# A change to a kernel

A Trainium2 kernel in Tile. Each change is traced through the code before it is run; then its result is given, and at the end why.

## The inputs

From the reference program:

~~~python
kernel_name = 'mk_prb_d2_jaxref_r8_03e24e'
~~~

The reference program's inputs, by name, type and shape:

~~~text
L0_attn_x: float32 [8, 256, 128]
L0_attn_Wq: float32 [128, 128]
L0_attn_bq: float32 [128]
L0_attn_Wk: float32 [128, 128]
L0_attn_bk: float32 [128]
L0_attn_Wv: float32 [128, 128]
L0_attn_bv: float32 [128]
L0_attn_Wo: float32 [128, 128]
L0_attn_bo: float32 [128]
L0_ffn_gate_w: float32 [8, 128]
L0_ffn_experts_gate_up: float32 [8, 352, 128]
L0_ffn_experts_down: float32 [8, 128, 176]
L0_ffn_shared_gate_w: float32 [352, 128]
L0_ffn_shared_up_w: float32 [352, 128]
L0_ffn_shared_down_w: float32 [128, 352]
L0_ffn_shared_expert_gate_w: float32 [1, 128]
L1_attn_Wq: float32 [128, 1024]
L1_attn_bq: float32 [1024]
L1_attn_Wkv: float32 [128, 256]
L1_attn_bkv: float32 [256]
L1_attn_Wo: float32 [1024, 128]
L1_ffn_wg_red: float32 [16, 128]
L1_ffn_wg: float32 [8, 16]
L1_ffn_w1: float32 [8, 128, 512]
L1_ffn_b1: float32 [8, 512]
L1_ffn_w2: float32 [8, 512, 128]
L1_ffn_b2: float32 [8, 128]
~~~

## The kernel

This version passes the check below. Parts that the changes do not touch are left out, as marked.

~~~python
import math
from contextlib import ExitStack
import concourse.bass as bass
import concourse.tile as tile
from concourse import mybir
from concourse.bass import ds, ts
from concourse.masks import make_causal_mask, make_identity, make_upper_triangular
from concourse._compat import with_exitstack
F32 = mybir.dt.float32
I32 = mybir.dt.int32
AF = mybir.ActivationFunctionType
ALU = mybir.AluOpType
AX = mybir.AxisListType
P = 128
B, S, E = 8, 256, 128
NT = B * S
NTILE = NT // P
BLK = 512
NBLK = NT // BLK
TPB = BLK // P
H0, D0 = 16, 8
NG = 4
ROW = 32
NE = 8
IC = 88
NE0 = NE + 2
H1 = 8
FF1 = 512
NFT = FF1 // P
SH = 352
CH = (128, 128, 96)
GRP = 4
NS0 = 2 * NTILE + NE - 1
NS1 = NTILE + NE - 1
RING0 = 9
YT = 8
GIVE = 8
TILES = 40
SHARED = TILES + NS0 * 5 // 4 + 3
BACK = SHARED + 2
COMBINE = BACK + 6
NORM1 = (COMBINE + 7, COMBINE + 13, COMBINE + 19)
PROJECT1 = COMBINE + 13
EPS_LN = 1e-5
EPS_WG = 1e-4
MASKED = -3.0e38
@with_exitstack
def two_layer_kernel(
    ctx: ExitStack,
    tc: tile.TileContext,
    x: bass.AP,
    wq0: bass.AP,
    wk0: bass.AP,
    wvg0: bass.AP,
    wo0: bass.AP,
    qb0: bass.AP,
    kb0: bass.AP,
    bv0: bass.AP,
    bo0: bass.AP,
    gu0: bass.AP,
    dn0: bass.AP,
    wq1: bass.AP,
    bq1: bass.AP,
    wk1: bass.AP,
    wv1: bass.AP,
    bk1: bass.AP,
    bv1: bass.AP,
    wo1: bass.AP,
    wg_red: bass.AP,
    wg: bass.AP,
    w1: bass.AP,
    b1: bass.AP,
    w2: bass.AP,
    b2: bass.AP,
    pe: bass.AP,
    out: bass.AP,
):
    nc = tc.nc
    const = ctx.enter_context(tc.tile_pool(name="const", bufs=1))
    wp = ctx.enter_context(tc.tile_pool(name="weights", bufs=1))
    work = ctx.enter_context(tc.tile_pool(name="work", bufs=2))
    small = ctx.enter_context(tc.tile_pool(name="small", bufs=3))
    big = ctx.enter_context(tc.tile_pool(name="big", bufs=2, space=bass.MemoryType.PSUM))
    one = ctx.enter_context(tc.tile_pool(name="one", bufs=3, space=bass.MemoryType.PSUM))
    def big_tile(name):
        return big.tile([P, 1024], F32, tag="big", name=name)
    def bank(name):
        return one.tile([P, 512], F32, tag="bank", name=name)
    def held(name):
        return one.tile([P, 512], F32, tag="held", name=name, bufs=1)
    def seq(ins):
        return tc.keep_in_program_order(ins)
    def ctile(shape, name, pool=const):
        return pool.tile(shape, F32, tag=name, name=name)
    acc = ctile([P, NTILE, E], "acc")
    x_t = x.rearrange("(t p) c -> p t c", p=P)
    out_t = out.rearrange("(t p) c -> p t c", p=P)
    for blk in range(NBLK):
        nc.sync.dma_start(acc[:, ts(blk, TPB), :], x_t[:, ts(blk, TPB), :])
    wq0_s = ctile([P, E], "wq0_s", wp)
    wk0_s = ctile([P, E], "wk0_s", wp)
    wvg0_s = ctile([P, E + NE + 1], "wvg0_s", wp)
    nc.scalar.dma_start(wq0_s, wq0)
    nc.scalar.dma_start(wk0_s, wk0)
    nc.scalar.dma_start(wvg0_s, wvg0)
    ident = ctile([P, P], "ident")
    make_identity(nc, ident)
    minus_half = ctile([P, TPB], "minus_half")
    nc.gpsimd.memset(minus_half, -0.5)
    mx = [ctile([P, 2, P], f"mx{i}") for i in range(2)]
# ... lines 111 to 132 left out
        at = D0 * ((g + 1) % NG)
# ... lines 134 to 142 left out
    gu0_s = wp.tile([P, RING0, 4, IC], F32, tag="up", name="gu0_s")
    dn0_s = wp.tile([IC, RING0, 2, E], F32, tag="down", name="dn0_s")
    shu_s = ctile([P, 2, SH], "shu_s", wp)
    shd_s = ctile([P, len(CH), E], "shd_s", wp)
    wq1_s = ctile([P, H1, P], "wq1_s", wp)
    wk1_s = ctile([P, P], "wk1_s", wp)
# ... lines 149 to 159 left out
    def output_loads():
        wo0_v = wo0.rearrange("(g j d) c -> j g d c", g=NG, d=D0)
        for j in range(4):
            nc.sync.dma_start(wo0_s[ds(ROW * j, ROW), :], wo0_v[j])
        bv0_v = bv0.rearrange("(g j d x) -> j g d x", g=NG, d=D0, x=1)
        for j in range(4):
            nc.sync.dma_start(bv0_s[ds(ROW * j, ROW), :], bv0_v[j])
        nc.sync.dma_start(bo0_s, bo0.partition_broadcast(P))
# ... lines 168 to 187 left out
        nc.sync.dma_start(wvg1_s[:, :P], wv1)
        nc.sync.dma_start(wo1_s, wo1.rearrange("(h d) c -> d h c", d=P))
    SC1 = 1.0 / math.sqrt(P)
    def l1_scale():
        pairs = [(wq1_s, wq1_s), (bq1_s, bq1_s), (peq_s[:, :P], pe_s[:, :P])]
        for n in range(P // ROW):
            pairs.append((peq_s[:, ds(P + ROW * n, ROW)], pe_s[:, ds(S - ROW * (n + 1), ROW)]))
        for dst, src in pairs:
            seq(nc.gpsimd.tensor_scalar_mul(dst, src, SC1))
    tri = ctile([P, P], "tri")
    starts = ctile([P, NE, NTILE], "starts")
    steps = ctile([P, NTILE], "steps")
    lane = ctile([P, P], "lane")
    count = lane[:, :NS0]
    zeros = ctile([P, E], "zeros")
    spare = ctile([P, 1], "spare")
    masks = [ctile([P, P], f"mask{t}") for t in range(2)]
    reverse = ctile([P, P], "reverse")
    VW = D0 + 1
    va_flat = const.tile([P, NTILE * H0 * VW + ROW - VW], F32, tag="va", name="va")
    va = va_flat[:, : NTILE * H0 * VW].rearrange("p (t h d) -> p t h d", t=NTILE, h=H0)
    def more_constants():
        seq(nc.gpsimd.memset(mx[1], 0.0))
        seq(nc.gpsimd.memset(va_flat[:, NTILE * H0 * VW :], 0.0))
        seq(nc.gpsimd.memset(va[:, :, :, D0 : D0 + 1].rearrange("p t h x -> p t (h x)"), 1.0))
        make_upper_triangular(nc, tri, 1.0, diag=False)
        seq(nc.gpsimd.memset(starts, 1.0))
        seq(nc.gpsimd.memset(starts[:, :, 0:1], 0.0))
        for dst, step in ((steps, P), (lane, 1)):
            seq(nc.gpsimd.iota(
                dst,
                [[step, dst.shape[1]]],
                base=0,
                channel_multiplier=0,
                allow_small_or_imprecise_dtypes=True,
            ))
        seq(nc.gpsimd.memset(zeros, 0.0))
        make_causal_mask(nc, masks[0], mask_val=MASKED)
        seq(nc.gpsimd.memset(masks[1], 0.0))
        for n in range(P // ROW):
            rows = masks[1][ds(ROW * n, ROW), :]
            seq(nc.gpsimd.affine_select(
                out=rows,
                in_=rows,
                compare_op=ALU.is_ge,
                fill=MASKED,
                base=P - ROW * (n + 1),
                pattern=[[-1, P]],
                channel_multiplier=1,
            ))
            seq(nc.gpsimd.tensor_copy(
                reverse[:, ds(ROW * n, ROW)], ident[:, ds(P - ROW * (n + 1), ROW)]
            ))
    dram = ctx.enter_context(tc.tile_pool(name="dram", bufs=1, space=bass.MemoryType.DRAM))
    xd = [dram.tile([n * P, E], F32, name=f"xd{i}") for i, n in enumerate((NS0, NS1))]
    vd = dram.tile([NT, P], F32, name="vd")
    yg = [dram.tile([n * P, E], F32, name=f"yg{i}") for i, n in enumerate((NS0, NS1))]
    wqkp = wp.tile([P, 2, 4, NG, D0], F32, tag="wqk", name="wqkp")
    wq0_p, wk0_p = (wqkp[:, n].rearrange("p j g d -> p (j g d)") for n in range(2))
    def l0_weight_order(n):
        seq(nc.vector.tensor_copy(
            wqkp[:, n], (wq0_s, wk0_s)[n].rearrange("p (g j d) -> p j g d", g=NG, d=D0)
        ))
    xT = ctile([P, B, 3 * P], "xT")
    def tokens(n):
        return xT[:, n // 2, ds(n % 2 * P, P)]
    def block(blk):
        return xT[:, ds(2 * blk, 2), :S]
    xn0 = work.tile([P, NTILE, E], F32, tag="c", name="xn0", bufs=1)
    held_tokens = [[], []]
    class Norm:
        def __init__(self, layer, blk):
            self.layer, self.blk, self.name = layer, blk, f"{layer}_{blk}"
        def moments(self):
            self.mv = small.tile([P, TPB, 2], F32, tag="ln_mv", name=f"mv_{self.name}")
            st = small.tile([P, TPB, 6], F32, tag="ln_st", name=f"st_{self.name}")
            for t in range(TPB):
                seq(nc.vector.bn_stats(st[:, t, :], acc[:, self.blk * TPB + t, :]))
            for t in range(TPB):
                seq(nc.vector.bn_aggr(self.mv[:, t, :], st[:, t, :]))
            self.rs = small.tile([P, TPB], F32, tag="ln_rs", name=f"rs_{self.name}")
            seq(nc.gpsimd.tensor_scalar_add(self.rs, self.mv[:, :, 1], EPS_LN))
            seq(nc.gpsimd.tensor_tensor(self.rs, self.rs, minus_half, ALU.pow))
        def scaled(self):
            off = small.tile([P, TPB], F32, tag="ln_off", name=f"off_{self.name}")
            seq(nc.vector.scalar_tensor_tensor(
                off, self.mv[:, :, 0], -1.0, self.rs, ALU.mult, ALU.mult
            ))
            if self.layer:
                self.xn = work.tile([P, TPB, E], F32, tag="xn", name=f"xn_{self.name}", bufs=NBLK)
            else:
                self.xn = xn0[:, ts(self.blk, TPB), :]
            for t in range(TPB):
                held_tokens[self.layer].append(self.xn[:, t, :])
            for t in range(TPB):
                seq(nc.scalar.activation(
                    self.xn[:, t, :],
                    acc[:, self.blk * TPB + t, :],
                    AF.Identity,
                    bias=off[:, t : t + 1],
                    scale=self.rs[:, t : t + 1],
                ))
        def turned(self):
            ps = bank(f"lnT_{self.name}")
            for t in range(TPB):
                seq(nc.tensor.transpose(ps[:, ts(t, P)], self.xn[:, t, :], ident))
            seq(nc.scalar.copy(block(self.blk), ps.rearrange("p (b s) -> p b s", b=2)))
            if self.layer:
                ps = bank(f"lnR_{self.name}")
                for t in range(2):
                    seq(nc.tensor.matmul(
                        ps[:, ts(t, P)],
                        lhsT=self.xn[:, 2 * t + 1, :],
                        rhs=reverse,
                        start=True,
                        stop=True,
                    ))
                seq(nc.scalar.copy(
                    xT[:, ds(2 * self.blk, 2), S:],
                    ps[:, :S].rearrange("p (b s) -> p b s", b=2),
                ))
    def softmax8(lg, nm, n):
        m = small.tile([P, n], F32, tag="r_m", name=f"r_m_{nm}")
        seq(nc.vector.tensor_reduce(m, lg, AX.X, ALU.max))
        d = small.tile([P, n, NE], F32, tag="r_d", name=f"r_d_{nm}", bufs=2)
        seq(nc.vector.tensor_tensor(d, lg, m.unsqueeze(2).to_broadcast([P, n, NE]), ALU.subtract))
        seq(nc.scalar.activation(d, d, AF.Exp))
        yield
        s = small.tile([P, n], F32, tag="r_s", name=f"r_s_{nm}")
        seq(nc.vector.tensor_reduce(s, d, AX.X, ALU.add))
        r = small.tile([P, n], F32, tag="r_r", name=f"r_r_{nm}")
        seq(nc.vector.reciprocal(r, s))
        sc = small.tile([P, n, NE], F32, tag="r_sc", name=f"r_sc_{nm}", bufs=2)
        seq(nc.vector.tensor_tensor(sc, d, r.unsqueeze(2).to_broadcast([P, n, NE]), ALU.mult))
        return sc
    def first_max(sc, nm, n, oh, m):
        seq(nc.vector.tensor_reduce(m, sc, AX.X, ALU.max))
        key = small.tile([P, n, NE], F32, tag="f_key", name=f"f_key_{nm}", bufs=2)
        seq(nc.vector.tensor_tensor(key, sc, m.unsqueeze(2).to_broadcast([P, n, NE]), ALU.is_equal))
        upto = small.tile([P, n, NE], F32, tag="f_upto", name=f"f_upto_{nm}", bufs=1)
# ... lines 328 to 338 left out
    def routing(nm, oh, n, r):
        def st(shape, name, dtype=F32):
            return small.tile(shape, dtype, tag=f"d_{name}", name=f"d_{name}_{nm}", bufs=1)
        N = NTILE * NE
        nk = oh.shape[1]
        yield
        ps = bank(f"rank_{nm}")
# ... lines 346 to 368 left out
        slot = st([P, NTILE, NE], "slot")
# ... lines 370 to 392 left out
        at = st([P, nk, NTILE, NE], "at")
# ... lines 394 to 414 left out
    def clear_slots(layer):
        n = NS1 if layer else NS0
        cleared[layer] = nc.sync.dma_start(
            xd[layer].rearrange("(p t) c -> p t c", t=n),
            zeros.unsqueeze(1).to_broadcast([P, n, E]),
        ).ins.name
    given = [[], []]
    def give(layer, tiles, r):
        pos = r.pos[:, :, tiles[0] : tiles[-1] + 1]
        idx = small.tile([P, 2, NTILE], I32, tag="give", name=f"give{layer}_{tiles[0]}")
        n, nk = len(tiles), pos.shape[1]
        seq(nc.gpsimd.tensor_copy(idx[:, :nk, :n], pos))
        for i, t in enumerate(tiles):
            for k in range(nk):
                ins = nc.gpsimd.indirect_dma_start(
                    out=xd[layer],
                    out_offset=bass.IndirectOffsetOnAxis(ap=idx[:, k, i : i + 1], axis=0),
                    in_=held_tokens[layer][t],
                    in_offset=None,
                    bounds_check=xd[layer].shape[0] - 1,
                    oob_is_err=False,
# ... lines 436 to 440 left out
                if len(given[layer]) > 1:
                    tc.add_manual_dep(ins.ins, cleared[layer], behind)
    def take(dsts, table, index):
        idx = small.tile([P, GRP], I32, tag="idx", name="idx")
        n = len(dsts)
        seq(nc.gpsimd.tensor_copy(idx[:, :n], index))
        for k, dst in enumerate(dsts):
            seq(nc.gpsimd.indirect_dma_start(
                out=dst,
                out_offset=None,
                in_=table,
                in_offset=bass.IndirectOffsetOnAxis(ap=idx[:, k : k + 1], axis=0),
# ... lines 453 to 455 left out
    def slot_tokens(layer, g, r):
        xs = work.tile([P, GRP, E], F32, tag="xs", name=f"xs{layer}_{g}")
        n = min(GRP, (NS1 if layer else NS0) - g * GRP)
        ins = nc.sync.dma_start(
            xs[:, :n, :],
            xd[layer][ds(g * GRP * P, n * P), :].rearrange("(t p) c -> p t c", p=P),
        )
        for earlier in given[layer]:
            tc.add_manual_dep(ins.ins, earlier, behind)
        return xs
    def put_results(layer, g, ys):
        n = min(GRP, (NS1 if layer else NS0) - g * GRP)
        nc.sync.dma_start(
            yg[layer][ds(g * GRP * P, n * P), :].rearrange("(t p) c -> p t c", p=P), ys[:, :n, :]
        )
    lg0 = ctile([P, NTILE, NE + 1], "lg0")
    qk = {}
    def l0_values(blk):
        for t2 in range(blk * TPB, (blk + 1) * TPB, 2):
            ps = bank(f"vg_{t2}")
            pv = ps[:, : 2 * (E + NE + 1)].rearrange("p (t c) -> p t c", t=2)
# ... lines 477 to 485 left out
    def l0_project(blk, n):
        if n == 0:
            both = work.tile([P, 2, NG, BLK], F32, tag="qk", name=f"qk0_{blk}")
            qk[blk] = (both[:, 0], both[:, 1])
        dst = qk[blk][n]
        ps = bank(f"qk0_{blk}_{n}")
# ... lines 492 to 494 left out
        if blk > 1:
            both = work.tile([P, BLK], F32, tag="xn", name=f"qk0_all_{blk}_{n}", bufs=NBLK)
# ... lines 497 to 517 left out
    def l1_shift(blk):
        seq(nc.gpsimd.tensor_tensor(
            acc[:, ts(blk, TPB), :],
            acc[:, ts(blk, TPB), :],
            bvo1_s.unsqueeze(1).to_broadcast([P, TPB, E]),
            ALU.add,
        ))
    def l1_gate_weights():
        sq = small.tile([NE, 16], F32, tag="wg_sq", name="wg_sq")
        seq(nc.vector.tensor_tensor(sq, wg_s, wg_s, ALU.mult))
        n2 = small.tile([NE, 1], F32, tag="wg_n2", name="wg_n2")
        seq(nc.vector.tensor_reduce(n2, sq, AX.X, ALU.add))
        n1 = small.tile([NE, 1], F32, tag="wg_n1", name="wg_n1")
# ... lines 531 to 533 left out
        rn = small.tile([NE, 1], F32, tag="wg_rn", name="wg_rn")
        seq(nc.vector.reciprocal(rn, n1))
        unit = small.tile([NE, 16], F32, tag="wg_u", name="wg_u")
        seq(nc.vector.tensor_scalar(unit, wg_s, rn, None, ALU.mult))
        yield
        ps = bank("wgT")
# ... lines 540 to 542 left out
        unitT = small.tile([16, NE], F32, tag="wg_uT", name="wg_uT")
# ... lines 544 to 548 left out
    def l1_value_bias():
        wsum = work.tile([P, 4, E], F32, tag="xs", name="wo1_sum")
        for n in (4, 2, 1):
            src = wsum if n < 4 else wo1_s
            seq(nc.gpsimd.tensor_tensor(
                wsum[:, :n, :], src[:, :n, :], src[:, ds(n, n), :], ALU.add
            ))
        yield
        ps = bank("bvo1")
        seq(nc.tensor.matmul(
            ps[:, :E], lhsT=bv1_s.to_broadcast([P, P]), rhs=wsum[:, 0, :], start=True, stop=True
        ))
        seq(nc.vector.tensor_copy(bvo1_s, ps[:, :E]))
    ws0 = ctile([P, NTILE], "ws0")
    wr0 = ctile([P, 2, NTILE], "wr0")
    def l0_router():
# ... lines 565 to 567 left out
        oh = small.tile([P, 2, NTILE, NE], F32, tag="f_oh", name="f_oh_l0", bufs=1)
        first_max(sc, "l0a", NTILE, oh[:, 0], wr0[:, 0])
        yield
        rest = small.tile([P, NTILE, NE], F32, tag="r_rest", name="rest", bufs=1)
        seq(nc.vector.scalar_tensor_tensor(rest, oh[:, 0], -2.0, sc, ALU.mult, ALU.add))
        first_max(rest, "l0b", NTILE, oh[:, 1], wr0[:, 1])
        slots = routing("l0", oh, NS0, r0)
        next(slots)
        yield
        next(slots)
        yield
        yield from slots
    r0 = Routing()
    def l0_weights(i):
        if i >= NS0:
            return
        e = nc.sync.value_load(r0.expert_i[0:1, i : i + 1], min_val=0, max_val=NE - 1)
        nc.sync.dma_start(gu0_s[:, i % RING0], gu0[:, ds(e, 1)].rearrange("p e c n -> p (e c) n"))
        nc.sync.dma_start(dn0_s[:, i % RING0], dn0[:, ds(e, 1)].rearrange("p e c n -> p (e c) n"))
    xs0, xg0, h0, ys0 = {}, {}, {}, {}
    def silu_times(dst, half, g, u):
        seq(nc.scalar.activation(half, g, AF.Tanh, scale=0.5))
        seq(nc.vector.scalar_tensor_tensor(half, half, 1.0, g, ALU.add, ALU.mult))
        seq(nc.vector.scalar_tensor_tensor(dst, half, 0.5, u, ALU.mult, ALU.mult))
    def l0_turn(i):
        g, t = divmod(i, GRP)
        if t == 0 and (g + 1) * GRP < NS0:
            xs0[g + 1] = slot_tokens(0, g + 1, r0)
        ps = bank(f"xg0_{i}")
        seq(nc.tensor.transpose(ps[:, :P], xs0[g][:, t, :], ident))
        xg0[i] = work.tile([P, P], F32, tag="xg0", name=f"xg0_{i}")
        seq(nc.scalar.copy(xg0[i], ps[:, :P]))
    def l0_up(i):
        ps = bank(f"u0_{i}")
        for c in range(4):
            seq(nc.tensor.matmul(
                ps[:IC, ts(c, P)],
                lhsT=gu0_s[:, i % RING0, c, :],
                rhs=xg0.get(i),
                start=True,
                stop=True,
            ))
        sg = work.tile([IC, 2 * P], F32, tag="xgT", name=f"sg0_{i}")
        h0[i] = work.tile([IC, 2, P], F32, tag="h1", name=f"h0_{i}", bufs=3)
        silu_times(
            h0[i].rearrange("p c n -> p (c n)"), sg, ps[:IC, : 2 * P], ps[:IC, 2 * P :]
        )
    def l0_down(i):
        g, t = divmod(i, GRP)
        ps = bank(f"d0_{i}")
        for c in range(2):
            seq(nc.tensor.matmul(
                ps[:, :P],
                lhsT=h0[i][:, c, :],
                rhs=dn0_s[:, i % RING0, c, :],
                start=(c == 0),
                stop=(c == 1),
            ))
        if t == 0:
            ys0[g] = work.tile([P, GRP, E], F32, tag="ys", name=f"ys0_{g}")
        seq(nc.scalar.copy(ys0[g][:, t, :], ps[:, :P]))
        l0_weights(i + RING0)
        if t == GRP - 1 or i == NS0 - 1:
            put_results(0, g, ys0[g])
    yt0 = {}
    def l0_back(t):
        yt0[t] = work.tile([P, 2, E], F32, tag="yt", name=f"yt0_{t}", bufs=YT)
        take([yt0[t][:, k, :] for k in range(2)], yg[0], r0.pos[:, :, t])
    def l0_combine(t):
        a = acc[:, t, :]
        for k in range(2):
            seq(nc.vector.scalar_tensor_tensor(
                a, yt0[t][:, k, :], wr0[:, k, t : t + 1], a, ALU.mult, ALU.add
            ))
    hs0 = {}
    def shared_up(blk, c):
        n = CH[c]
        if c == 0:
            hs0[blk] = work.tile([P, len(CH), BLK], F32, tag="c", name=f"hs_{blk}", bufs=1)
        ps = [bank(f"sh_{blk}_{c}_{k}") for k in range(2)]
        for k in range(2):
            seq(nc.tensor.matmul(
                ps[k][:n, :],
                lhsT=shu_s[:, k, ds(P * c, n)],
                rhs=block(blk),
                start=True,
                stop=True,
            ))
        sg = work.tile([P, BLK], F32, tag="xgT", name=f"sg_{blk}_{c}")
        silu_times(hs0[blk][:n, c, :], sg[:n, :], ps[0][:n, :], ps[1][:n, :])
    def shared_down(blk):
        h = hs0[blk]
        ps = bank(f"ds_{blk}")
        for t in range(TPB):
            for c, n in enumerate(CH):
                seq(nc.tensor.matmul(
                    ps[:, ts(t, P)],
                    lhsT=h[:n, c, ts(t, P)],
                    rhs=shd_s[:n, c, :],
                    start=(c == 0),
                    stop=(c == len(CH) - 1),
                ))
        for t in range(TPB):
            n = blk * TPB + t
            a = acc[:, n, :]
            seq(nc.vector.scalar_tensor_tensor(
                a, ps[:, ts(t, P)], ws0[:, n : n + 1], a, ALU.mult, ALU.add
            ))
    lg1 = ctile([P, NTILE, NE], "lg1")
    def l1_values(blk):
        v = work.tile([P, TPB, P], F32, tag="xs", name=f"v1_{blk}")
        for t2 in range(0, TPB, 2):
            ps = bank(f"vg1_{blk}_{t2}")
            pv = ps[:, : 2 * (P + NE)].rearrange("p (t c) -> p t c", t=2)
            n = blk * TPB + t2
            for t in range(2):
                seq(nc.tensor.matmul(
                    pv[:, t, :],
                    lhsT=tokens(n + t),
                    rhs=wvg1_s,
                    start=True,
                    stop=True,
                ))
            seq(nc.scalar.copy(v[:, ds(t2, 2), :], pv[:, :, :P]))
            seq(nc.scalar.copy(lg1[:, ds(n, 2), :], pv[:, :, P:]))
        nc.sync.dma_start(
            vd.rearrange("(t p) c -> p t c", p=P)[:, ts(blk, TPB), :], v
        )
    qk1 = {}
    def queries(blk):
        return xT[:, ds(2 * blk, 2), :].rearrange("p b (t c) -> p b t c", t=3)[:, :, 0:3:2, :]
    def l1_project(blk):
        qT = work.tile([P, H1, BLK], F32, tag="qk", name=f"qT1_{blk}")
        kT = work.tile([P, BLK], F32, tag="kT1", name=f"kT1_{blk}")
        qk1[blk] = (qT, kT)
        for h in range(-1, H1):
            pos = (pe_s if h < 0 else peq_s).unsqueeze(1).to_broadcast([P, 2, S])
            ps = bank(f"qk1_{blk}_{h}")
            seq(nc.tensor.matmul(
                ps,
                lhsT=wk1_s if h < 0 else wq1_s[:, h, :],
                rhs=block(blk) if h < 0 else queries(blk),
                start=True,
                stop=True,
            ))
            seq(nc.vector.scalar_tensor_tensor(
                (kT if h < 0 else qT[:, h, :]).rearrange("p (b s) -> p b s", b=2),
                ps.rearrange("p (b s) -> p b s", b=2),
                bk1_s if h < 0 else bq1_s[:, h : h + 1],
                pos,
                ALU.add,
                ALU.add,
            ))
            yield
    project1 = l1_project(0)
    routing0 = l0_router()
    plan = {}
    def at_place(n, f, *args):
        plan.setdefault(n, []).append((f, args))
    def l0_begin():
        for i in range(RING0):
            l0_weights(i)
        xs0[0] = slot_tokens(0, 0, r0)
    def l0_tile(i):
        if i > 1:
            l0_down(i - 2)
        if i < NS0:
            l0_up(i)
        if i + 1 < NS0:
            l0_turn(i + 1)
    for n in range(0, GIVE + 3, 2):
        at_place(n, lambda: next(routing0, None))
    at_place(GIVE, give, 0, range(NTILE), r0)
    at_place(TILES - 6, l0_begin)
    at_place(TILES + 20, clear_slots, 1)
    at_place(TILES - 1, l0_turn, 0)
    for i in range(NS0 + 2):
        at_place(TILES + i * 5 // 4, l0_tile, i)
    for blk in range(NBLK):
        for c in range(len(CH)):
            at_place(SHARED + 2 * (4 * blk + c), shared_up, blk, c)
        at_place(SHARED + 2 * (4 * blk + 3), shared_down, blk)
    for t in range(NTILE):
        at_place(BACK + t * 3 // 2, l0_back, t)
        at_place(COMBINE + t * 3 // 2, l0_combine, t)
    norm1 = [Norm(1, blk) for blk in range(NBLK)]
    for blk, n in enumerate(NORM1):
        at_place(n, norm1[blk].moments)
        at_place(n + 2, norm1[blk].scaled)
        at_place(n + 4, norm1[blk].turned)
    gate = l1_gate_weights()
    for n in range(4):
        at_place(TILES + 8 * n + 18, lambda: next(gate, None))
    at_place(TILES + 15, l1_scale)
    value_bias = l1_value_bias()
    for n in range(2):
        at_place(TILES + 4 * n + 22, lambda: next(value_bias, None))
    for n in range(H1 + 1):
        at_place(PROJECT1 + n, lambda: next(project1, None))
    for blk, n in enumerate(NORM1):
        at_place(n + 6, l1_values, blk)
        at_place(n + 3, l1_shift, blk)
    def between(place):
        for f, args in plan.pop(place, ()):
            f(*args)
    SC0 = 1.0 / math.sqrt(D0)
    NI = 2 * NG
    def max_scores(b, i, ps):
        g, half = divmod(i, 2)
        qT, kT = qk[b // 2]
        o = (b % 2) * S
        pv = ps.rearrange("p (j t k) -> p j t k", j=2, t=2)
        def mm(t, jj):
            r = ROW * (2 * half + jj)
            seq(nc.tensor.matmul(
                pv[:, jj, t, :],
                lhsT=qT[r : r + ROW, g, ds(o + t * P, P)],
                rhs=kT[r : r + ROW, g, ds(o, S)],
                start=True,
                stop=True,
            ))
        return [(mm, t, jj) for t in range(2) for jj in range(2)]
    def max_rows(b, i, ps):
        g, half = divmod(i, 2)
        pv = ps.rearrange("p (j t k) -> p j t k", j=2, t=2)
        m = mx[b % 2].rearrange("p t (j r) -> p j t r", r=ROW)
        seq(nc.vector.tensor_reduce(
            m[:, ds(2 * half, 2), :, D0 * ((g + 1) % NG)], pv, AX.X, ALU.max, negate=True
        ))
    qas = work.tile([P, 2, NG, S], F32, tag="h", name="qas", bufs=1)
    def l0_augment(b):
        qT, _ = qk[b // 2]
        ps = bank(f"mT_{b}")
        for t in range(2):
            seq(nc.tensor.transpose(ps[:, ts(t, P)], mx[b % 2][:, t, :], ident))
        qa = qas[:, b % 2]
        for g in range(NG):
            seq(nc.vector.scalar_tensor_tensor(
                qa[:, g, :],
                ps[:, :S],
                turn[:, g : g + 1],
                qT[:, g, ds((b % 2) * S, S)],
                ALU.mult,
                ALU.add,
            ))
        return qa
    def exp_scores(b, i, qa, ps):
        g, half = divmod(i, 2)
        _, kT = qk[b // 2]
        o = (b % 2) * S
        pv = ps.rearrange("p (j c q) -> p j c q", j=2, c=2)
        def mm(c, jj):
            r = ROW * (2 * half + jj)
            seq(nc.tensor.matmul(
                pv[:, jj, c, :],
                lhsT=kT[r : r + ROW, g, ds(o + c * P, P)],
                rhs=qa[r : r + ROW, g, :],
                start=True,
                stop=True,
            ))
        return [(mm, c, jj) for c in range(2) for jj in range(2)]
    def exponentials(b, i, ps):
        eT = work.tile([P, 2, 2, S], F32, tag="e", name=f"eT_{b}_{i}", bufs=4)
        seq(nc.scalar.activation(eT.rearrange("p j c q -> p (j c q)"), ps, AF.Exp, scale=SC0))
        return eT
    def issue(*lists):
        for n in range(0, 4, 2):
            for calls in lists:
                for f, *args in calls[n : n + 2]:
                    f(*args)
    def l0_pv(b, g, eTs, po):
        for c in range(2):
            for j in range(4):
                o = ((2 * b + c) * H0 + 4 * g + j) * VW
                seq(nc.tensor.matmul(
                    po[ds(ROW * j, ROW), ts(g % 2, S)],
                    lhsT=va_flat[:, ds(o, ROW)],
                    rhs=eTs[j // 2][:, j % 2, c, :],
                    start=(c == 0),
                    stop=(c == 1),
                ))
    NQ = S // ROW
    def l0_normalise(b, gp, po, at):
        nm = f"{b}_{gp}"
        ot = work.tile([P, 2, NQ, ROW], F32, tag="ot0", name=f"ot0_{nm}", bufs=1)
        seq(nc.vector.transpose(ot.rearrange("p g n r -> p (g n r)"), po))
        rec = small.tile([P, 2, NQ], F32, tag="rec0", name=f"rec0_{nm}")
        seq(nc.vector.reciprocal(rec, ot[:, :, :, D0]))
        seq(nc.vector.tensor_tensor(
            at[:, :, ds(2 * gp, 2), :].rearrange("p n g d -> p g n d"),
            ot[:, :, :, :D0],
            rec.unsqueeze(3).to_broadcast([P, 2, NQ, D0]),
            ALU.mult,
        ))
    def l0_turn_back(b, at):
        aT = work.tile([P, S], F32, tag="aT0", name=f"aT0_{b}")
        seq(nc.vector.transpose(aT, at.rearrange("p n g d -> p (n g d)")))
        return aT
    def l0_finish(b, aT):
        po2 = bank(f"wo0_{b}")
        for t in range(2):
            seq(nc.tensor.matmul(
                po2[:, ts(t, P)], lhsT=aT[:, ts(t, P)], rhs=wo0_s, start=True, stop=True
            ))
        a = acc[:, ds(2 * b, 2), :].rearrange("p t c -> p (t c)")
        seq(nc.vector.tensor_tensor(a, po2[:, :S], a, ALU.add))
    def keep_warm(n):
        for _ in range(n):
            ps = bank("warm")
            seq(nc.tensor.matmul(ps, lhsT=ident, rhs=block(0), start=True, stop=True))
    def first_scores(i):
        pair = [big_tile(f"s1_0_{i + h}") for h in range(2)]
        issue(*(max_scores(0, i + h, pair[h]) for h in range(2)))
        return pair
    norm0 = [Norm(0, blk) for blk in range(NBLK)]
    ps = bank("warm_first")
    for _ in range(14):
        seq(nc.tensor.matmul(ps[:, :P], lhsT=ident, rhs=ident, start=True, stop=True))
    l0_weight_order(0)
    norm0[0].moments()
    l0_weight_order(1)
    norm0[1].moments()
    norm0[0].scaled()
    norm0[0].turned()
    norm0[1].scaled()
    norm0[2].moments()
    norm0[3].moments()
    output_loads()
    seq(nc.vector.tensor_scalar(qkb[:, 0, :], own, hb[:, 0:1], None, ALU.mult))
    seq(nc.vector.scalar_tensor_tensor(
        qkb[:, 1, :], own, hb[:, 1:2], turn, ALU.mult, ALU.add
    ))
    for n in range(2):
        for _ in l0_project(0, n):
            pass
    more_constants()
    pair = first_scores(0)
    norm0[1].turned()
    norm0[2].scaled()
    for n in range(NBLK):
        for h in range(2):
            max_rows(0, 2 * n + h, pair[h])
        l0_values(n)
        if n == 0:
            norm0[3].scaled()
            later_loads()
            clear_slots(0)
        if n + 1 < NBLK:
            pair = first_scores(2 * n + 2)
        if n + 2 < NBLK:
            norm0[n + 2].turned()
        if n < 2:
            keep_warm(1)
    next(routing0)
    ps = bank("bvo")
    seq(nc.tensor.matmul(
        ps[:, :E], lhsT=bv0_s.to_broadcast([P, P]), rhs=wo0_s, start=True, stop=True
    ))
    seq(nc.vector.tensor_tensor(bo0_s, ps[:, :E], bo0_s, ALU.add))
    for blk in range(NBLK):
        seq(nc.gpsimd.tensor_tensor(
            acc[:, ts(blk, TPB), :],
            acc[:, ts(blk, TPB), :],
            bo0_s.unsqueeze(1).to_broadcast([P, TPB, E]),
            ALU.add,
        ))
    def l0_drain(b, g, eTs, po, at):
        l0_pv(b, g, eTs, po)
        if g % 2 == 1:
            l0_normalise(b, g // 2, po, at)
    for n in range(1, TILES - 6, 2):
        at_place(n, keep_warm, 1)
    done = None
    late = None
    keep_warm(2)
    qa = l0_augment(0)
    for b in range(B):
        at = work.tile([P, NQ, NG, D0], F32, tag="at0", name=f"at0_{b}")
        for g in range(NG):
            if g % 2 == 0:
                po = held(f"pv0_{b}_{g}")
            eTs = []
            for half in range(2):
                i, i1 = 2 * g + half, 2 * g + 1 - half
                place = 2 * (b * NI + i)
                lists = []
                if b + 1 < B:
                    ps1 = big_tile(f"s1_{b + 1}_{i1}")
                    lists.append(max_scores(b + 1, i1, ps1))
                ps2 = big_tile(f"s2_{b}_{i}")
                issue(*lists, exp_scores(b, i, qa, ps2))
                if b + 1 < B:
                    max_rows(b + 1, i1, ps1)
                eTs.append(exponentials(b, i, ps2))
                between(place)
                if b % 2 == 0 and b + 2 < B and i in (2, 4):
                    later = l0_project(b // 2 + 1, i // 2 - 1)
                if b % 2 == 0 and b + 2 < B and i in (2, 3, 4, 5):
                    next(later, None)
                if i == NI - 1 and b + 1 < B:
                    qa = l0_augment(b + 1)
                if half == 0 and late is not None:
                    l0_drain(*late)
                    if g == 1 and done is not None:
                        l0_finish(*done)
                        done = None
                if i == 1 and done is not None:
                    done = (done[0], l0_turn_back(*done))
                between(place + 1)
            late = (b, g, eTs, po, at)
        done = (b, at)
    for n in sorted(plan):
        between(n)
    def l0_end(first, second):
        l1_scores(first)
        l1_maxima(first)
        l0_drain(*last0)
        l1_scores(second)
        l0_finish(B - 1, l0_turn_back(*done))
        norm1[NBLK - 1].moments()
        l1_maxima(second)
    last0 = late
    NQ1 = P // ROW
    NK1 = S // ROW
    vrep = const.tile([P, 2, NK1, P], F32, tag="va", name="vrep")
    score1 = ctile([P, NTILE], "score1")
    def l1_spread(b):
        for n in range(NQ1):
            nc.sync.dma_start(
                vrep[ds(ROW * n, ROW), b % 2],
                vd[ds(b * S, S), :].rearrange("(j k) c -> k j c", k=ROW),
            )
    def l1_router():
        sc = yield from softmax8(lg1, "l1", NTILE)
        oh = small.tile([P, 1, NTILE, NE], F32, tag="f_oh", name="f_oh_l1", bufs=1)
        first_max(sc, "l1", NTILE, oh[:, 0], score1)
        yield from routing("l1", oh, NS1, r1)
    def l1_weights(i):
        if i >= NS1:
            return
        w = ring[i % len(ring)]
        r = nc.sync.value_load(r1.expert_i[0:1, i : i + 1], min_val=0, max_val=NE - 1)
        nc.sync.dma_start(w[:, 0, :], w1[ds(r, 1)].rearrange("e c f -> c (e f)"))
# ... lines 1011 to 1015 left out
        nc.sync.dma_start(
            bias2[:, i % len(ring), :],
            b2[ds(r, 1), :].rearrange("e c -> (e c)").partition_broadcast(P),
        )
    xgT1, h1, ys1 = {}, {}, {}
    def l1_gathered(g):
        n = min(GRP, NS1 - g * GRP)
        ps = bank(f"xgT_{g}")
        for t in range(n):
            seq(nc.tensor.transpose(ps[:, ts(t, P)], ahead[g][:, t, :], ident))
        xgT1[g] = work.tile([P, GRP * P], F32, tag="xgT", name=f"xgT_{g}")
        seq(nc.vector.tensor_copy(xgT1[g][:, : n * P], ps[:, : n * P]))
        if (g + 2) * GRP < NS1:
            ahead.append(slot_tokens(1, g + 2, r1))
    def l1_up(i):
        g, t = divmod(i, GRP)
        ps = bank(f"u1_{i}")
        for f in range(NFT):
            seq(nc.tensor.matmul(
                ps[:, ts(f, P)],
                lhsT=ring[i % len(ring)][:, 0, ts(f, P)],
                rhs=xgT1[g][:, ts(t, P)],
                start=True,
                stop=True,
            ))
        h1[i] = work.tile([P, NFT, P], F32, tag="h1", name=f"h1_{i}", bufs=3)
        for f in range(NFT):
            seq(nc.scalar.activation(
                h1[i][:, f, :], ps[:, ts(f, P)], AF.Gelu, bias=own_b1[:, i, f : f + 1]
            ))
    def l1_down(i):
        g, t = divmod(i, GRP)
        n = i % len(ring)
        ps = bank(f"d1_{i}")
        for f in range(NFT):
            seq(nc.tensor.matmul(
                ps[:, :P],
                lhsT=h1[i][:, f, :],
                rhs=ring[n][:, 1, ts(f, E)],
                start=(f == 0),
                stop=(f == NFT - 1),
            ))
        if t == 0:
            ys1[g] = work.tile([P, GRP, E], F32, tag="ys", name=f"ys1_{g}")
        seq(nc.vector.tensor_tensor(ys1[g][:, t, :], ps[:, :P], bias2[:, n, :], ALU.add))
        l1_weights(i + len(ring))
        if t == GRP - 1 or i == NS1 - 1:
            put_results(1, g, ys1[g])
    def l1_experts():
        l1_gathered(0)
        for i in range(NS1 + 2):
            if i < NS1:
                l1_up(i)
            if i % GRP == GRP - 2 and (i // GRP + 1) * GRP < NS1:
                l1_gathered(i // GRP + 1)
            if i > 1:
                l1_down(i - 2)
            yield
# ... lines 1074 to 1076 left out
    for tag, n in (("up", 3), ("down", 2)):
        w = wp.tile([P, n, 2, FF1], F32, tag=tag, name=f"w_{tag}")
        ring += [w[:, i] for i in range(n)]
    bias2 = wp.tile([P, len(ring), E], F32, tag="wqk", name="bias2")
    PARTS = ((0, 0, H1), (1, 0, H1 // 2), (1, H1 // 2, H1 // 2))
    class Part:
        def __init__(self, b, k):
            self.b = b
            self.t, self.h0, self.nh = PARTS[k]
            self.nk = (self.t + 1) * P
            self.name = f"{b}_{k}"
# ... lines 1088 to 1090 left out
        u.ps = big_tile(f"s_{u.name}")
# ... lines 1092 to 1100 left out
    def l1_maxima(u):
        diag = u.sc[:, :, ds(u.t * P, P)]
        seq(nc.vector.tensor_tensor(
            diag, diag, masks[u.t].unsqueeze(1).to_broadcast([P, u.nh, P]), ALU.add
        ))
        u.m = small.tile([P, H1], F32, tag="m1", name=f"m1_{u.name}")
        seq(nc.vector.tensor_reduce(u.m[:, : u.nh], u.sc, AX.X, ALU.max, negate=True))
    def l1_exp(u):
        u.p = work.tile([P, u.nh, u.nk], F32, tag="e", name=f"p_{u.name}", bufs=4)
        u.sums = small.tile([P, H1], F32, tag="sums1", name=f"sums1_{u.name}")
        for h in range(u.nh):
            seq(nc.scalar.activation(
                u.p[:, h, :],
                u.sc[:, h, :],
                AF.Exp,
                bias=u.m[:, h : h + 1],
                accum_out=u.sums[:, h : h + 1],
            ))
    def l1_exp_table():
        seq(nc.scalar.activation(spare, minus_half[:, 0:1], AF.Exp))
    def l1_weigh(u):
        rec = small.tile([P, H1], F32, tag="rec1", name=f"rec1_{u.name}")
        seq(nc.vector.reciprocal(rec[:, : u.nh], u.sums[:, : u.nh]))
        engine = nc.vector if (u.b, u.t, u.h0) in ON_VECTOR else nc.gpsimd
        seq(engine.tensor_tensor(
            u.p, u.p, rec[:, : u.nh].unsqueeze(2).to_broadcast([P, u.nh, u.nk]), ALU.mult
        ))
    ON_VECTOR = ((6, 0, 0), (6, 1, H1 // 2), (7, 0, 0), (7, 1, H1 // 2))
    turned = {}
    def l1_turn(u):
        if u.t == 0:
            turned[u.b] = work.tile([P, H1, 3 * P], F32, tag="c", name=f"pT_{u.name}", bufs=1)
        seq(nc.vector.transpose(
            turned[u.b][:, ds(u.h0, u.nh), ds(u.t * P, u.nk)], u.p
        ))
    def l1_banks(b):
        return [bank(f"o_{b}_{n}") for n in range(NQ1 - 1)] + [held(f"o_{b}")]
    def l1_pv(b, tt, po):
        pT = turned[b]
        calls = []
        for n in range(NQ1):
            last = (n, NK1 - 1 - n)
            if len(tt) == 1 or n == 0:
                order = [((t,), j) for t in tt for j in range(last[t] + 1)]
            else:
                order = [(tt, 0), *(((1,), j) for j in range(n + 1, last[1] + 1))]
                order += [(tt, j) for j in range(1, n + 1)]
            at = 0
            for t, j in order:
                end = order[-1] == (t, j) or (n == 0 and j == last[t[0]])
                calls.append((at, n, t, j, j == 0, end))
                at += len(t)
        for at, n, t, j, start, stop in sorted(calls):
            r = ROW * n
            blocks = pT[r : r + ROW, :, ds((t[0] * NQ1 + j) * ROW, ROW)]
            if len(t) > 1:
                blocks = pT[r : r + ROW, :, : 2 * P].rearrange(
                    "p h (t k) -> p t h k", t=2
                )[:, :, :, ds(j * ROW, ROW)]
            seq(nc.tensor.matmul(
                po[n][:, ds(t[0] * H1 * ROW, len(t) * H1 * ROW)],
                lhsT=vrep[r : r + ROW, b % 2, j, :],
                rhs=blocks,
# ... lines 1164 to 1166 left out
    def l1_out(tt, po, oT):
        for n in range(NQ1):
            src = po[n].rearrange("p (t h q) -> p t h q", t=2, h=H1)
            dst = oT.rearrange("p h (n q) -> p n h q", q=ROW)[:, n : NK1 - n : NK1 - 1 - 2 * n]
            seq(nc.scalar.copy(dst[:, tt], src[:, tt]))
    def l1_finish(b, tt, oT):
        ps = (bank if b + 1 < B else big_tile)(f"wo1_{b}_{tt[0]}")
        for t in tt:
            for h in range(H1):
                seq(nc.tensor.matmul(
                    ps[:, ts(t, P)],
                    lhsT=oT[:, h, ts(t, P)],
                    rhs=wo1_s[:, h, :],
                    start=(h == 0),
                    stop=(h == H1 - 1),
                ))
        n, c = 2 * b + tt[0], ds(tt[0] * P, len(tt) * P)
        a = acc[:, ds(n, len(tt)), :].rearrange("p t c -> p (t c)")
        seq(nc.vector.tensor_tensor(a, ps[:, c], a, ALU.add))
        if b >= 6:
            nc.sync.dma_start(out_t[:, ds(n, len(tt)), :], acc[:, ds(n, len(tt)), :])
    def l1_route(pieces):
        for _ in range(pieces):
            next(routing1, None)
    def l1_first_weights():
        for i in range(len(ring)):
            l1_weights(i)
    def l1_back(n):
        yt1[n] = work.tile([P, 2, E], F32, tag="yt", name=f"yt1_{n}", bufs=YT)
        take([yt1[n][:, k, :] for k in range(2)], yg[1], r1.pos[:, 0, ds(n, 2)])
    def l1_combine(n):
        for k in range(2):
            a = acc[:, n + k, :]
            seq(nc.vector.scalar_tensor_tensor(
                a, yt1[n][:, k, :], score1[:, n + k : n + k + 1], a, ALU.mult, ALU.add
            ))
        if n < 12:
            nc.sync.dma_start(out_t[:, ds(n, 2), :], acc[:, ds(n, 2), :])
# ... lines 1205 to 1209 left out
    def at1(place, f, *args):
        between1.setdefault(place, []).append((f, args))
    def fill(b, k):
        for f, args in between1.get((b, k), ()):
            f(*args)
# ... lines 1215 to 1222 left out
    for n in range(4):
        at1((2, n - 1), give, 1, range(4 * n, 4 * n + 4), r1)
    at1((2, 2), lambda: ahead.append(slot_tokens(1, 0, r1)))
    at1((3, 0), lambda: ahead.append(slot_tokens(1, 1, r1)))
    experts1 = l1_experts()
    def l1_some(n):
        for _ in range(n):
            next(experts1, None)
    for n, tiles in enumerate((4, 3, 3, 3, 3, 3, 3, 3)):
        at1((3 + n // 3, n % 3), l1_some, tiles)
    for n, place in enumerate(((5, 2), (5, 2), (5, 2), (6, 0), (6, 2), (6, 2), (6, 2), (7, 0))):
        at1(place, l1_back, (2 * n + 12) % NTILE)
    for n, place in enumerate(((6, 1), (6, 1), (7, 2), (7, 2), (7, 2), (7, 2), (7, 2), (7, 2))):
        at1(place, l1_combine, (2 * n + 12) % NTILE)
    oT = None
    def l1_previous(b):
        nonlocal oT
        if b > 0:
            po = l1_banks(b - 1)
            l1_pv(b - 1, (0, 1), po)
            if b + 1 < B:
                l1_spread(b + 1)
            oT = work.tile([P, H1, S], F32, tag="h", name=f"oT_{b - 1}", bufs=1)
            l1_out(slice(None), po, oT)
    def l1_pieces(n):
        for _ in range(n):
            next(project1, None)
    for b in range(B):
        u = [Part(b, k) for k in range(len(PARTS))]
        if b % 2 == 0 and b + 2 < B:
            project1 = l1_project(b // 2 + 1)
# ... lines 1254 to 1294 left out
    oT = work.tile([P, H1, S], F32, tag="h", name=f"oT_{b}", bufs=1)
# ... lines 1296 to 1302 left out
def _positions(n, d):
    import numpy as np
    pos = np.arange(n, dtype=np.float32)[:, None]
    inv = np.exp(np.float32(-math.log(10000.0)) * np.arange(0, d, 2, dtype=np.float32) / np.float32(d))
    ang = pos * inv[None, :]
    pe = np.zeros((n, d), np.float32)
    pe[:, 0::2] = np.sin(ang)
    pe[:, 1::2] = np.cos(ang)
    return pe.T
def _layout(i):
    import numpy as np
    def head_rows(bias):
        rows = np.zeros((4, ROW, NG), np.float32)
        rows[:, :D0, :] = bias.reshape(NG, 4, D0).transpose(1, 2, 0)
        return rows
# ... lines 1318 to 1321 left out
    half = 2 * IC
    sg, su = i["L0_ffn_shared_gate_w"], i["L0_ffn_shared_up_w"]
    shared = [np.concatenate([sg[o : o + half], su[o : o + half]]) for o in (0, half)]
    gu = np.concatenate([i["L0_ffn_experts_gate_up"], np.stack(shared)])
    sd = i["L0_ffn_shared_down_w"]
# ... lines 1327 to 1356 left out
def kernel(**inputs):
# ... lines 1358 to 1363 left out
    for name, a in _layout(given).items():
        a = np.ascontiguousarray(a)
        arrays[f"in_{name}_dram"] = a
        args.append(
            nc.dram_tensor(
# ... lines 1369 to 1371 left out
    args.append(nc.dram_tensor("out_0_dram", (NT, E), F32, kind="ExternalOutput").ap())
# ... lines 1373 to 1377 left out
~~~

## The check

Each version is built for the chip and then run in the instruction-level simulator with its race detector on. The run must end, and the outputs must be finite and agree with the reference within bounds. A version can fail by a data race, a semaphore race, a deadlock, NaN or inf, wrong values, a read of memory that it has not written, or a refusal by the build. The simulator fills memory that was never written with NaN and refuses most reads of bytes that still belong to an earlier tile. Tile gives a tile its slot at its first write; tiles of one tag take their slots in the order in which the code first writes them, while other ready work may be reordered; a deadlock over slots is found when the kernel is built.

## Change 1, to the kernel above

~~~diff
--- before.py
+++ after.py
@@ -35,9 +35,9 @@
 RING0 = 9
 YT = 8
 GIVE = 8
-TILES = 40
-SHARED = TILES + NS0 * 5 // 4 + 3
-BACK = SHARED + 2
+SHARED = 10
+TILES = 29
+BACK = TILES + NS0 * 3 // 2 + 5
 COMBINE = BACK + 6
 NORM1 = (COMBINE + 7, COMBINE + 13, COMBINE + 19)
 PROJECT1 = COMBINE + 13
@@ -253,7 +253,8 @@
         return xT[:, n // 2, ds(n % 2 * P, P)]
     def block(blk):
         return xT[:, ds(2 * blk, 2), :S]
-    xn0 = work.tile([P, NTILE, E], F32, tag="c", name="xn0", bufs=1)
+    room = work.tile([P, NTILE + 2 * TPB, E], F32, tag="c", name="room", bufs=1)
+    xn0 = room[:, :NTILE, :]
     held_tokens = [[], []]
     class Norm:
         def __init__(self, layer, blk):
@@ -643,7 +644,9 @@
     def shared_up(blk, c):
         n = CH[c]
         if c == 0:
-            hs0[blk] = work.tile([P, len(CH), BLK], F32, tag="c", name=f"hs_{blk}", bufs=1)
+            last = work.tile([P, BLK], F32, tag="ys", name=f"hs_{blk}")
+            hs0[blk] = [room[:, ds(NTILE + TPB * k, TPB), :] for k in range(2)]
+            hs0[blk] = [h.rearrange("p t c -> p (t c)") for h in hs0[blk]] + [last]
         ps = [bank(f"sh_{blk}_{c}_{k}") for k in range(2)]
         for k in range(2):
             seq(nc.tensor.matmul(
@@ -654,7 +657,7 @@
                 stop=True,
             ))
         sg = work.tile([P, BLK], F32, tag="xgT", name=f"sg_{blk}_{c}")
-        silu_times(hs0[blk][:n, c, :], sg[:n, :], ps[0][:n, :], ps[1][:n, :])
+        silu_times(hs0[blk][c][:n, :], sg[:n, :], ps[0][:n, :], ps[1][:n, :])
     def shared_down(blk):
         h = hs0[blk]
         ps = bank(f"ds_{blk}")
@@ -662,7 +665,7 @@
             for c, n in enumerate(CH):
                 seq(nc.tensor.matmul(
                     ps[:, ts(t, P)],
-                    lhsT=h[:n, c, ts(t, P)],
+                    lhsT=h[c][:n, ts(t, P)],
                     rhs=shd_s[:n, c, :],
                     start=(c == 0),
                     stop=(c == len(CH) - 1),
@@ -742,7 +745,7 @@
     at_place(TILES + 20, clear_slots, 1)
     at_place(TILES - 1, l0_turn, 0)
     for i in range(NS0 + 2):
-        at_place(TILES + i * 5 // 4, l0_tile, i)
+        at_place(TILES + i * 3 // 2, l0_tile, i)
     for blk in range(NBLK):
         for c in range(len(CH)):
             at_place(SHARED + 2 * (4 * blk + c), shared_up, blk, c)
@@ -761,7 +764,7 @@
     at_place(TILES + 15, l1_scale)
     value_bias = l1_value_bias()
     for n in range(2):
-        at_place(TILES + 4 * n + 22, lambda: next(value_bias, None))
+        at_place(TILES + 4 * n + 21, lambda: next(value_bias, None))
     for n in range(H1 + 1):
         at_place(PROJECT1 + n, lambda: next(project1, None))
     for blk, n in enumerate(NORM1):
@@ -935,7 +938,7 @@
         l0_pv(b, g, eTs, po)
         if g % 2 == 1:
             l0_normalise(b, g // 2, po, at)
-    for n in range(1, TILES - 6, 2):
+    for n in range(1, SHARED, 2):
         at_place(n, keep_warm, 1)
     done = None
     late = None
~~~

### Trace

1. The diff, hunk by hunk.
 - Constants: `SHARED = 10`, `TILES = 29`, `BACK = TILES + NS0 * 3 // 2 + 5`. With NS0 = 39 this gives BACK 92, COMBINE 98, NORM1 (105, 111, 117), PROJECT1 111.
 - `room` replaces `xn0` in tag `c` (SBUF, bufs=1) with shape [P, 24, 128]; `xn0` becomes its first 16 rows.
 - `shared_up` keeps chunks 0 and 1 of the hidden rows in `room` rows 16..23 and chunk 2 in a [P, 512] tile of tag `ys`.
 - The `silu_times` destination and the `shared_down` `lhsT` are reindexed to match.
 - `l0_tile` spacing goes from 5/4 to 3/2 places.
 - `value_bias` starts at offset 21 instead of 22; it touches `wsum` of tag `xs`.
 - `keep_warm` stops at place 9.

2. Space. `room` takes 24·128·4 = 12288 bytes per partition. The later tile of tag `c`, `turned[u.b]`, is [P, 8, 384] = 12288 bytes, so the tag's maximum is unchanged. The new `ys` tile takes 2048 bytes, equal to `ys0` at [P, 4, 128]. No pool grows.

3. Shapes. For k = 0 and 1 the slice is `ds(16 + 4k, 4)`, rows 16..19 and 20..23, each contiguous, so `p t c -> p (t c)` gives [P, 512]. `hs0[blk][c][:n, :]` matches `sg[:n, :]`. In the down step, `h[c][:n, ts(t, P)]` is [n, 128] starting at partition 0, against `shd_s[:n, c, :]`. For c = 2, 96 partitions are written and 96 read. The operands are SBUF for the stationary read and SBUF for the vector write, as before.

4. Does `xn0` as a slice break its users? `xn0[:, ts(blk, TPB), :]` slices an access pattern, and rows 0..15 are the four blocks. `held_tokens[0]` still receives [P, 128] rows that `scaled` writes before `give` at place 8. Rows 16..23 overlap none of them, so the hidden rows cannot overwrite tokens that the scatter is still reading.

5. Reuse of `room` rows between blocks. Block 0: ups at 10, 12, 14, down at 16. Block 1: 18, 20, 22, down at 24. Block 2: 26, 28, 30, down at 32. Block 3: 34, 36, 38, down at 40. The rows are no longer renewed by a fresh tile, so the vector write at 18 must follow the matmul reads at 16. Both go through one tile, and Tile's access tracking makes that WAR wait. The same tracking covers the RAW from place 10 to 16.

6. Slots of `ys` (bufs=2). First writes: chunk 2 of blocks 0, 1, 2 at 14, 22, 30. `l0_down(0)` is inside `l0_tile(2)`, place 29 + 3 = 32, and writes `ys0_0`. `l0_down(4)` is inside `l0_tile(6)`, place 38, and writes `ys0_1`. Block 3's chunk 2 is also at 38, after it, because the tile loop registers first. Could this close a cycle? `hs_2` takes the slot freed at 16; `ys0_0` takes the one freed at 24; `ys0_1` waits on `shared_down(2)` at 32. `hs_3` waits on `put_results(0, 0)`, issued by `l0_down(3)` in `l0_tile(5)` at 36. `ys0_2` at `l0_tile(10)`, place 44, finds block 3 released at 40 and `ys0_1` sent at 42 (`l0_tile(9)`). Each wait points to earlier code. That `hs_3` is requested with `tile()` at 34 does not matter, since the slot comes at first write.

7. `wsum` in `xs` (bufs=2). `l0_tile(i)` calls `l0_turn(i + 1)`. Offset 21 is i = 14, whose `l0_turn(15)` is the last read of `xs0[3]`; `value_bias` comes after it at that place, so `wsum` gets that slot while `xs0[4]` holds the other. `l0_tile(15)` at offset 22 requests `xs0[5]`, which must wait for `wsum`. Its release is the matmul at offset 25. `xs0[5]` is first read by `l0_turn(20)` in `l0_tile(19)`, offset 28. On the tensor engine 25 precedes 28. Can the blocked load starve the engine through the sync queue before then? The matmuls of tiles 15..17 use weights requested nine tiles earlier and tokens in `xs0[4]`. The sync queue drains once the bias matmul runs, so no cycle forms.

8. Inputs of the earlier shared expert. `block(blk)` is `xT`, filled by `norm0[blk].turned` before the main loop; its first overwrite is `norm1[0].turned` at 109, past the last shared read at 36..38. `shu_s` and `shd_s` are loaded in left-out lines, inside or near `later_loads`, which is called before the loop. The shared expert first reads `ws0` at 16. Its write is in the left-out lines of `l0_router` or a helper, but the generator is advanced before the loop and at 0, 2, ..., 10, all before 16. No printed place after 16 advances it.

9. `l0_begin` at 23 reads `r0.expert_i` and loads slots; the last router piece is at 10 and the scatter is at 8. `slot_tokens` adds edges on every entry of `given[layer]`, filled by then. This also keeps the reads behind the scatter.

10. PSUM banks (tag `bank`, 3 slots). `shared_up` takes two. `l0_project` pieces for block 1 surround place 10 and those for block 2 fall in 36..43; the generator's body is partly left out. If one bank is held across its yield, two remain, exactly what `shared_up` needs, and `silu_times` frees both before the following user. An `l0_up` or `l0_turn` bank at the same place is evacuated by code written before `shared_up`.

11. `xgT` (bufs=2): `sg_{blk}_{c}` and `sg0_{i}` now alternate. Each is written by Tanh and consumed by the next two vector instructions of the same call, so no holder waits on later code.

12. The end of the experts. `l0_tile(40)` is at 29 + 60 = 89 and issues the last `put_results`; `l0_back(0)` is at 92, so every row of `yg[0]` has its write issued in code before the gather, and DRAM tiles are tracked. For block 0, combines at 98, 99, 101, 102 precede `moments` at 105; block 1's 104, 105, 107, 108 precede 111; block 2's 110, 111, 113, 114 precede 117. `shared_down` of all blocks is done by 40, and its additions to `acc` share the vector queue with `l0_finish`. The last combine is at 120, below 128. `yt` with 8 slots holds about four tiles at once.

13. Other shifted work. `l1_scale` at 44 and the gate pieces at 47..71 precede their readers from 111. The layer-0 weight rings have the same modulus and order. `project1` at 111 wants a `qk` slot: block 2's is free after batch 5, place 95. `turned` in layer 1 waits for `room`, whose last access is at 40.

14. Weighing. No step found a cycle of waits, an unwritten read or an overlap. The riskiest new access is chunk 2 of block 3 entering `ys` among the expert results; `put_results(0, g, ys0[g])` at place 36 frees its slot before 38. Next is `wsum`, closed by the matmul at offset 25. The residual doubt is the left-out generator bodies. The forecast is that the version passes.

Verdict before the run: it passes the check (chance of passing: 86 in 100).

### Result

The version passed the check. It also gave the right result on a Trainium2 chip.

## Why change 1 passed

A near version deadlocked:

~~~text
DeadlockException: Deadlock detected!
Tile wo1_sum_1921 (needed by I-1922, InstTensorTensor from kernel.py::554) is waiting for a slot of tag 'xs' of pool 'work' (bufs=2); all of that tag's slots are held by xs0_4_1725, xs0_5_1915.
If the tiles on a line above must be live at the same time, raise bufs= for their tag or give some of them another tag.
  line 1376, in kernel: with tile.TileContext(nc) as tc:
~~~

From that version to this one:

~~~diff
--- before.py
+++ after.py
@@ -765,5 +765,5 @@
     value_bias = l1_value_bias()
     for n in range(2):
-        at_place(TILES + 4 * n + 22, lambda: next(value_bias, None))
+        at_place(TILES + 4 * n + 21, lambda: next(value_bias, None))
     for n in range(H1 + 1):
         at_place(PROJECT1 + n, lambda: next(project1, None))
~~~

The tightest place is tag `xs` (`bufs=2`), shared by `wsum` and the token tiles. Under the new spacing `TILES + i * 3 // 2`, `l0_tile(14)` runs at offset 21 and its `l0_turn(15)` makes the last read of `xs0[3]`. `TILES + 4 * n + 21` puts the first write of `wsum` just after it, so `wsum` takes that slot beside `xs0_4`. `xs0_5`, requested by `l0_tile(15)` at offset 22, waits for the bias matmul at offset 25. Its own first reader, `l0_turn(20)`, is at offset 28, after that matmul on the tensor engine, so no cycle forms.

With `+ 22`, `wsum` comes after `l0_tile(15)` at the same place, so `xs0_5` has the free slot. The message says this: `wo1_sum_1921` waits while `xs0_4_1725` and `xs0_5_1915` hold both slots. `xs0_4` is last read by `l0_turn(19)`, in `l0_tile(18)` at offset 27. The bias matmul that reads `wsum` stands at offset 26, and `seq` keeps it ahead of that transpose: a cycle, likely the one found.

The earlier kernel's offset 22 was safe: with `i * 5 // 4`, `l0_tile(18)` was already placed there, before `wsum`.

The rule is that first writes take slots in code order, which the section on the check states. The near version never became a program.

The trace in hindsight. The forecast was right. Step 7 decided it: it placed `l0_turn(15)` at offset 21, `xs0[5]` at 22, the matmul at 25 and `l0_turn(20)` at 28, and all four recount correctly. It did not say that one place later would deadlock. One detail in it is false without consequence: `l0_up(15)` uses `xg0[15]`, turned from `xs0[3]`, not tokens in `xs0[4]`.

Step 10's "surround place 10" holds: `next(later, None)` runs after `between` of places 4, 6, 8 and 10, so three pieces for block 1 precede that place's `shared_up` and one follows it. That step rested on the left-out body of `l0_project`, and step 8 on left-out writers of `shu_s`, `shd_s` and `ws0`. The pass settles those doubts for this version.

To carry over. When the spacing of an interleaved schedule changes, recompute for each visitor tile in a shared tag which holder's last read stands before its first write, and whether its own reader stands ahead of the release of a holder it must wait for on an engine kept in program order.
